# A change to a kernel

A Trainium2 kernel in raw Bass. Each change is traced through the code before it is run; then its result is given, and at the end why.

## The inputs

From the reference program:

~~~python
kernel_name = 'mk_decoder_preln_d1_seqx_r4_a5c9f9'
~~~

The reference program's inputs, by name, type and shape:

~~~text
x: float32 [16, 256, 256]
ctx_1024: float32 [16, 256, 256]
L0_attn_w_qkv: float32 [256, 768]
L0_attn_w_out: float32 [256, 256]
L0_attn_b_out: float32 [256]
L0_xattn_ln_media_w: float32 [256]
L0_xattn_ln_media_b: float32 [256]
L0_xattn_ln_lat_w: float32 [256]
L0_xattn_ln_lat_b: float32 [256]
L0_xattn_Wq: float32 [256, 512]
L0_xattn_Wk: float32 [256, 512]
L0_xattn_Wv: float32 [256, 512]
L0_xattn_Wout: float32 [512, 256]
L0_ffn_Wm: float32 [256, 256]
L0_ffn_bm: float32 [256]
L0_ffn_expert_emb: float32 [32, 16]
L0_ffn_W1: float32 [16, 32, 128]
L0_ffn_b1: float32 [16, 128]
L0_ffn_W2: float32 [16, 128, 32]
L0_ffn_b2: float32 [16, 32]
L0_ffn_Wo: float32 [256, 256]
L0_ffn_bo: float32 [256]
~~~

## The kernel

This version passes the check below. Parts that the changes do not touch are left out, as marked.

~~~python
from contextlib import ExitStack
import numpy as np
import concourse.bass as bass
from concourse import mybir
F32 = mybir.dt.float32
F16 = mybir.dt.float16
ALU = mybir.AluOpType
ACT = mybir.ActivationFunctionType
AX = mybir.AxisListType.X
P = 128
B, S, D = 16, 256, 256
TILES = B * S // P
# ... lines 13 to 18 left out
HF, HD, E, I = 8, 32, 16, 128
CH = 512
CHUNKS = B * S // CH
CT_ = CH // P
class Count:
    def __init__(self, sem, credit):
        self.sem, self.credit = sem, credit
    def at(self, n):
        return n + self.credit
# ... lines 28 to 40 left out
    def sem(self, name, credit=0):
# ... lines 42 to 44 left out
def ln_statistics(nc, dve, env, x, n, mean_var, done, at=0):
# ... lines 46 to 65 left out
def self_attention(nc, X, C, ident, x_raw, c_raw, qk_parts, x_in, context, ident_in, w_qkv, w_out, b_out, rope):
    PAIRS = H1 // 2
    HP = PAIRS // 2
    with Env(nc, "p1") as env:
        wqkv = env.sb("wqkv", [P, 2, 3 * D])
        wrot = env.sb("wrot", [P, 2, 2 * D])
        wout = env.sb("wout", [P, 2, D])
        bout = env.sb("bout", [P, QT, D])
# ... lines 74 to 78 left out
        xn = env.sb("xn", [P, QT, D])
        xnT = env.sb("xnT", [P, 2, S])
# ... lines 81 to 93 left out
        on = env.sb("on", [P, QT, D])
        onT = env.sb("onT", [P, 2, S])
        res = env.sb("res", [P, QT, D])
# ... lines 97 to 105 left out
        xnT_ps = env.sem("xnT_ps")
# ... lines 107 to 110 left out
        hi_ready = env.sem("hi_ready")
        lo_ready = env.sem("lo_ready", 2)
        stored = env.sem("stored", 32)
# ... lines 114 to 139 left out
        def _(sp):
            sp.sem_inc(stored.sem, stored.credit)
# ... lines 142 to 148 left out
            for t in range(QT):
                sp.dma_start(bout[:, t, :], b_out.rearrange("(a n) -> a n", a=1).broadcast_to([P, D])
# ... lines 151 to 155 left out
            def stack(b, n):
                half = n // 2
                pairs = slice(HP * half, HP * half + HP)
                sp.wait_ge(lo_ready.sem, lo_ready.at(4 * b + n + 1))
                sp.dma_start(qk_parts[n], parts[:, n % 2, :, :]).then_inc(stored.sem, 16)
                sp.wait_ge(stored.sem, stored.at(16 * (4 * b + n + 1)))
# ... lines 162 to 174 left out
        def _(dve):
# ... lines 176 to 187 left out
            for half in range(2):
                for k in range(2):
                    src = wqkv[:, k, 0:2 * D].rearrange("p (h j) -> p h j", j=DH1)
# ... lines 191 to 193 left out
            def later_stats(b):
                for t in range(QT):
                    nc.vector.bn_stats(x_raw[:, bass.ds(QT * b + t, 1), :].rearrange("p a s -> p (a s)"),
                                       X[:, bass.ds(QT * b + t, 1), :].rearrange("p a d -> p (a d)"))
            def context_stats(b):
                for t in range(QT):
                    nc.vector.bn_stats(c_raw[:, bass.ds(QT * b + t, 1), :].rearrange("p a s -> p (a s)"),
                                       C[:, bass.ds(QT * b + t, 1), :].rearrange("p a d -> p (a d)"))
            def normalise(b):
                if not isinstance(b, int) or b > 0:
                    dve.wait_ge(xnT_ps.sem, xnT_ps.at(b))
                for t in range(QT):
                    nc.vector.tensor_scalar(xn[:, t, :], X[:, bass.ds(QT * b + t, 1), :].rearrange("p a d -> p (a d)"),
                                            mv[:, bass.ds(QT * b + t, 1), 0:1].rearrange("p a d -> p (a d)"),
                                            rstd[:, bass.ds(QT * b + t, 1)],
                                            ALU.subtract, ALU.mult).then_inc(xn_ready.sem, 1)
# ... lines 210 to 227 left out
            def over_sums(b, a):
# ... lines 229 to 233 left out
                for g in range(2):
                    rows = slice(QT * 4 * g, QT * 4 * (g + 1))
                    cols = slice((2 * a + g) * 4 * DH1, (2 * a + g + 1) * 4 * DH1)
                    ins = nc.vector.tensor_tensor(
                        on[:, :, cols].rearrange("p t (h j) -> p t h j", j=DH1),
# ... lines 239 to 242 left out
            def finish(b):
                dve.wait_ge(out_ps.sem, out_ps.at(b + 1))
                nc.vector.tensor_tensor(res[:], ps_m[:].rearrange("p (t d) -> p t d", t=QT), bout[:], ALU.add
                                        ).then_inc(res_ready.sem, 1)
                dve.wait_ge(res_ready.sem, res_ready.at(b + 1))
                nc.vector.tensor_tensor(X[:, bass.ds(QT * b, QT), :], X[:, bass.ds(QT * b, QT), :], res[:],
                                        ALU.add).then_inc(x_done.sem, 1)
            def body(b, before, more, ahead):
                for u in range(PAIRS):
# ... lines 252 to 254 left out
                    elif before:
                        evacuate_pT(b - 1, PAIRS - 1)
                    if before and u == 2:
                        over_sums(b - 1, 1)
                    if before and u == 4:
                        finish(b - 1)
                    if more and u in ROPE_STEP:
                        rope_mul(b + 1, ROPE_STEP.index(u))
                    if u == 0:
                        context_stats(b)
                    if u == 3 and ahead:
                        normalise(b + 2)
                    if u == 6:
                        over_sums(b, 0)
                    if before and u == 7:
                        dve.wait_ge(x_done.sem, x_done.at(b))
                        later_stats(b - 1)
            normalise(0)
            for n in range(4):
                rope_mul(0, n)
            normalise(1)
# ... lines 276 to 283 left out
            finish(B - 1)
# ... lines 285 to 287 left out
        def _(pool):
            for c in (qk_sum, lo_ready):
                pool.sem_inc(c.sem, c.credit)
            def rope_add(b, n):
                pool.wait_ge(qk_mul.sem, qk_mul.at(4 * b + n + 1))
                pool.wait_ge(lo_ready.sem, lo_ready.at(4 * b + n - 1))
# ... lines 294 to 296 left out
                pool.wait_ge(hi_ready.sem, hi_ready.at(4 * b + n + 1))
                nc.gpsimd.tensor_tensor(parts[:, n % 2, 1, :], qkf[:, n % 2, :], parts[:, n % 2, 0, :], ALU.subtract
                                        ).then_inc(lo_ready.sem, 1)
# ... lines 300 to 303 left out
        def _(act):
# ... lines 305 to 309 left out
            def evacuate_xnT(b):
                act.wait_ge(xnT_ps.sem, xnT_ps.at(b + 1))
                act.wait_ge(v_ps.sem, v_ps.at(b))
                nc.scalar.activation(xnT[:], ps_m[:].rearrange("p (k s) -> p k s", k=2), ACT.Copy
                                     ).then_inc(xnT_ready.sem, 1)
            def high_part(b, n):
                act.wait_ge(qk_sum.sem, qk_sum.at(4 * b + n + 1))
                act.wait_ge(stored.sem, stored.at(16 * (4 * b + n - 1)))
                nc.scalar.activation(parts[:, n % 2, 0, :], qkf[:, n % 2, :], ACT.Copy).then_inc(hi_ready.sem, 1)
            def evacuate_v(b):
                act.wait_ge(v_ps.sem, v_ps.at(b + 1))
                act.wait_ge(o_ps.sem, o_ps.at(4 * b))
                for t in range(QT):
                    ins = nc.scalar.activation(v[:, t, :, 0:DH1],
                                               ps_p[1][:, t * D:(t + 1) * D].rearrange("p (h j) -> p h j", h=H1), ACT.Copy)
# ... lines 325 to 351 left out
            def body(b, before, more):
                load_table(b)
                for u in range(PAIRS):
# ... lines 355 to 357 left out
                    elif before:
                        evacuate_pT(b - 1, PAIRS - 1)
                    if more and u == 0:
                        evacuate_xnT(b + 1)
                    if before and u == 1:
# ... lines 363 to 365 left out
                    if before and u == 3:
# ... lines 367 to 369 left out
                    if more and u - 1 in ROPE_STEP:
                        high_part(b + 1, ROPE_STEP.index(u - 1))
            evacuate_xnT(0)
            for n in range(4):
                high_part(0, n)
# ... lines 375 to 382 left out
        def _(pe):
# ... lines 384 to 386 left out
            def transpose_xn(b):
                pe.wait_ge(xn_ready.sem, xn_ready.at(2 * b + 2))
                pe.wait_ge(on_ready.sem, on_ready.at(2 * b - 3))
                for t in range(QT):
                    for k in range(2):
                        ins = pe.transpose(ps_m[:, k * S + t * P:k * S + (t + 1) * P], xn[:, t, k * P:(k + 1) * P],
                                           ident[:])
                ins.then_inc(xnT_ps.sem, 1)
            def project_qk(b, n):
# ... lines 396 to 400 left out
                col = (n % 2) * D + (n // 2) * P
                for j, w in enumerate((wqkv, wrot)):
                    for k in range(2):
                        ins = pe.matmul(ps_p[n % 2][:, j * S:(j + 1) * S], w[:, k, col:col + P], xnT[:, k, :],
                                        start=(k == 0), stop=(k == 1), skip_group_check=True)
                ins.then_inc(qk_ps.sem, 1)
            def project_v(b):
                pe.wait_ge(qk_mul.sem, qk_mul.at(4 * b + 4))
                for t in range(QT):
                    for k in range(2):
                        ins = pe.matmul(ps_p[1][:, t * D:(t + 1) * D], xnT[:, k, t * P:(t + 1) * P],
                                        wqkv[:, k, 2 * D:3 * D], start=(k == 0), stop=(k == 1), skip_group_check=True)
# ... lines 413 to 433 left out
            def values(b, g):
# ... lines 435 to 439 left out
                for kt in range(2):
                    for j in range(4):
                        h = 4 * g + j
                        ins = pe.matmul(ps_o[32 * j:32 * j + 32, 0:S], v[:, kt, h, :], pT[:, h % 8, kt, :],
                                        start=(kt == 0), stop=(kt == 1), skip_group_check=True)
                ins.then_inc(o_ps.sem, 1)
            def outputs_to_tokens(b, a):
                pe.wait_ge(oT_ready.sem, oT_ready.at(4 * b + 2 * a + 2))
                if a:
                    pe.wait_ge(xnT_ready.sem, xnT_ready.at(min(b + 3, B) if isinstance(b, int) else b + 3))
# ... lines 450 to 463 left out
            def project_out(b):
                pe.wait_ge(onT_ready.sem, onT_ready.at(b + 1))
                for t in range(QT):
                    for k in range(2):
                        ins = pe.matmul(ps_m[:, t * D:(t + 1) * D], onT[:, k, t * P:(t + 1) * P], wout[:, k, :],
                                        start=(k == 0), stop=(k == 1), skip_group_check=True)
                ins.then_inc(out_ps.sem, 1)
            def body(b, before, more):
                for u in range(PAIRS):
# ... lines 473 to 475 left out
                    elif before:
# ... lines 477 to 481 left out
                    if before and u == 1:
                        values(b - 1, 3)
                    if before and u == 2:
                        outputs_to_tokens(b - 1, 1)
                    if before and u == 3:
                        transpose_on(b - 1)
                    if before and u == 4:
                        project_out(b - 1)
                    if u in (3, 5, 7):
                        values(b, u // 2 - 1)
                    if more and u in ROPE_STEP:
                        project_qk(b + 1, ROPE_STEP.index(u))
# ... lines 494 to 507 left out
            project_out(B - 1)
def cross_attention(nc, X, C, ident, x_raw, c_raw, media_w, media_b, lat_w, lat_b, Wq, Wk, Wv, Wout):
    PAIRS = H2 // 2
    KT = KV // P
    with Env(nc, "p2") as env:
# ... lines 513 to 515 left out
        wout = env.sb("wout", [P, PAIRS, D])
# ... lines 517 to 523 left out
        xn = env.sb("xn", [P, 2, QT, D])
# ... lines 525 to 542 left out
        xnT_ps = env.sem("xnT_ps")
# ... lines 544 to 566 left out
        def _(sp):
            for w, src in ((wq, Wq), (wk, Wk), (wv, Wv), (wout, Wout)):
                sp.dma_start(w[:], src.rearrange("(k p) n -> p k n", p=P)).then_inc(loaded.sem, 16)
            for n, src in enumerate((media_w, media_b, lat_w, lat_b)):
# ... lines 571 to 574 left out
        def _(dve):
# ... lines 576 to 578 left out
            for a, raw in enumerate((c_raw, x_raw)):
# ... lines 580 to 595 left out
            def normalise(b):
                for a, src in enumerate((C, X)):
                    for t in range(QT):
                        nc.vector.tensor_scalar(
                            xn[:, a, t, :], src[:, bass.ds(QT * b + t, 1), :].rearrange("p a d -> p (a d)"),
                            mv[:, a, bass.ds(QT * b + t, 1), 0:1].rearrange("p a d -> p (a d)"),
                            rstd[:, bass.ds(TILES * a + QT * b + t, 1)],
                            ALU.subtract, ALU.mult).then_inc(xn_ready.sem, 1)
            def spread_k(b, j):
                dve.wait_ge(k_ps.sem, k_ps.at(4 * b + j + 1))
                dve.wait_ge(s_ps.sem, s_ps.at(16 * (b - 1) + 4 * j + 4))
                for hh in range(2):
                    r = slice(DH2 * hh, DH2 * hh + DH2)
# ... lines 609 to 631 left out
            def later_stats(b):
                for t in range(QT):
                    nc.vector.bn_stats(x_raw[:, bass.ds(QT * b + t, 1), :].rearrange("p a s -> p (a s)"),
                                       X[:, bass.ds(QT * b + t, 1), :].rearrange("p a d -> p (a d)"))
            def finish(b):
                dve.wait_ge(out_ps.sem, out_ps.at(b + 1))
                nc.vector.tensor_tensor(X[:, bass.ds(QT * b, QT), :], X[:, bass.ds(QT * b, QT), :],
                                        ps_m[:].rearrange("p (t d) -> p t d", t=QT), ALU.add).then_inc(x_done.sem, 1)
            def body(b, before, more):
                for u in range(10):
# ... lines 642 to 647 left out
                    if before and u == 1:
                        finish(b - 1)
# ... lines 650 to 653 left out
                    if more and u in (5, 6, 7, 9):
                        spread_k(b + 1, (5, 6, 7, 9).index(u))
                if before:
                    dve.wait_ge(x_done.sem, x_done.at(b))
                    later_stats(b - 1)
            normalise(0)
            for j in range(PAIRS):
                spread_k(0, j)
            normalise(1)
            body(0, False, True)
            normalise(2)
            with dve.Fori(1, B - 2) as b:
                body(b, True, True)
                normalise(b + 2)
            body(B - 2, True, True)
            body(B - 1, True, False)
            finish(B - 1)
# ... lines 671 to 673 left out
        def _(act):
# ... lines 675 to 681 left out
            def evacuate_kvT(b, a):
                act.wait_ge(xnT_ps.sem, xnT_ps.at(2 * b + a + 1))
# ... lines 684 to 711 left out
            def body(b, more):
                for u in range(10):
# ... lines 714 to 723 left out
                    if more and u in (4, 5, 6, 8):
                        evacuate_q(b + 1, (4, 5, 6, 8).index(u))
# ... lines 726 to 734 left out
        def _(pe):
# ... lines 736 to 738 left out
            def transpose_xn(b, a):
                pe.wait_ge(xn_ready.sem, xn_ready.at(4 * b + 2 * a + 2))
                pe.wait_ge(x_done.sem, x_done.at(b - 1))
                pe.wait_ge(kvT_ready.sem, kvT_ready.at(4 * b + 2 * a))
                for t in range(QT):
                    for k in range(2):
                        ins = pe.transpose(ps_m[:, k * S + t * P:k * S + (t + 1) * P], xn[:, a, t, k * P:(k + 1) * P],
                                           ident[:])
                ins.then_inc(xnT_ps.sem, 1)
# ... lines 748 to 760 left out
            def project_v(b, tiles):
                for t in tiles:
# ... lines 763 to 792 left out
            def values(b, j):
# ... lines 794 to 799 left out
                for kt in range(KT):
                    for hh in range(2):
                        h = 2 * j + hh
                        ins = pe.matmul(ps_o[DH2 * hh:DH2 * hh + DH2, 0:S], v[:, kt, h * DH2:(h + 1) * DH2],
                                        pT[:, h % 4, kt, :], start=(kt == 0), stop=(kt == KT - 1), skip_group_check=True)
                ins.then_inc(o_ps.sem, 1)
            def project_out(b):
                pe.wait_ge(oT_ready.sem, oT_ready.at(4 * b + 4))
                pe.wait_ge(kvT_ready.sem, kvT_ready.at(min(4 * b + 8, 4 * B) if isinstance(b, int) else 4 * b + 8))
                for t in range(QT):
                    for j in range(PAIRS):
                        ins = pe.matmul(ps_m[:, t * D:(t + 1) * D], oT[:, j, t * P:(t + 1) * P], wout[:, j, :],
                                        start=(j == 0), stop=(j == PAIRS - 1), skip_group_check=True)
                ins.then_inc(out_ps.sem, 1)
            def body(b, before, more):
                for u in range(8):
# ... lines 816 to 818 left out
                    if before and u == 0:
                        project_out(b - 1)
# ... lines 821 to 840 left out
            project_out(B - 1)
H_SCALE, W_SCALE = 16.0, 256.0
def ffn(nc, X, ident, x_raw, h_parts, gates_t, Wm, bm, expert_emb, rank, W1, b1, W2, b2, Wo, bo, fold_in, out):
# ... lines 844 to 847 left out
    G = CT_ * HF
    with Env(nc, "p3") as env:
        wm = env.sb("wm", [P, 2, D])
# ... lines 851 to 858 left out
        xn = env.sb("xn", [P, CT_, D])
        xnT = env.sb("xnT", [P, 2, CH])
        hf = env.sb("hf", [P, 2, CH])
        hs = env.sb("hs", [P, 2, CH])
        hi = env.sb("hi", [P, 2, CH], F16)
        lo = env.sb("lo", [P, 2, CH], F16)
# ... lines 865 to 870 left out
        gates = env.sb("gates", [P, CT_, HF * E])
        gT = env.sb("gT", [P, CH])
# ... lines 873 to 877 left out
        wo = env.sb("wo", [P, 2, D])
        bob = env.sb("bob", [P, 2, D])
        fold = env.sb("fold", [P, HD])
        hx = env.sb("hx", [K1 + 3, HF, CH], F16)
        gb = env.sb("gb", [P, 2, G4, CH])
        act_out = env.sb("act_out", [P, 8, CH])
        pr = env.sb("pr", [P, 2, G4, CH])
        half = env.sb("half", [P, 2, CH])
        sums = env.sb("sums", [P, 8, CH])
        comb = env.sb("comb", [P, 2, CH])
        y = env.sb("y", [P, 2, 2, D])
        b1f = pr[0:1].rearrange("p a g t -> p a (g t)")
        w1f = sums[0:K1, 0:E * I // CH].rearrange("p a (e i) -> p (a e) i", i=I)
        ps_f = env.psum("f")
        ps_u = [env.psum(f"u{i}") for i in range(4)]
        ps_e = [env.psum(f"e{i}") for i in range(2)]
        ps_y = env.psum("y")
# ... lines 895 to 897 left out
        xnT_ps = env.sem("xnT_ps")
# ... lines 899 to 902 left out
        hi_ready = env.sem("hi_ready")
        lo_ready = env.sem("lo_ready", 2)
        logits_ps = env.sem("logits_ps", 1)
# ... lines 906 to 909 left out
        gT_ready = env.sem("gT_ready", 1)
        hi_stored, lo_stored = env.sem("hi_stored", 16), env.sem("lo_stored", 16)
        gT_stored = env.sem("gT_stored", 16)
# ... lines 913 to 917 left out
        gelu_done = env.sem("gelu_done", 4)
# ... lines 919 to 922 left out
        c_ps = env.sem("c_ps", 2)
        comb_ready = env.sem("comb_ready", 1)
        y_ps = env.sem("y_ps", 2)
        y_part = env.sem("y_part", 1)
        y_ready = env.sem("y_ready")
        y_stored = [env.sem(f"y_stored{i}", 16) for i in range(2)]
        block = env.block()
# ... lines 930 to 935 stand in the diff
            sp.dma_start(wm[:], Wm.rearrange("(k p) n -> p k n", p=P)).then_inc(loaded.sem, 16)
            sp.dma_start(rk[:], rank).then_inc(loaded.sem, 16)
            for m in range(2):
                sp.dma_start(bias[:, m:m + 1], bm[m * P:(m + 1) * P].rearrange("(p a) -> p a", a=1)
                             ).then_inc(loaded.sem, 16)
            for j in range(4):
                sp.dma_start(emb[HD * j:HD * (j + 1), E * j:E * (j + 1)], expert_emb).then_inc(loaded.sem, 16)
            for r in range(3):
                sp.dma_start(w1f[HD * r:HD * (r + 1), :, :], W1.rearrange("e d i -> d e i")).then_inc(w_loaded.sem, 16)
            sp.dma_start(b1f[:, 0, :], b1.rearrange("(a e) i -> a (e i)", a=1)).then_inc(w_loaded.sem, 16)
            sp.dma_start(w2[:], W2.rearrange("e i o -> i e o")).then_inc(w_loaded.sem, 16)
            for j in range(4):
                sp.dma_start(b2c[HD * j:HD * (j + 1), :], b2.rearrange("(g j) o -> j o g", j=4)[j],
                             allow_slow_non_contiguous=True).then_inc(w_loaded.sem, 16)
            sp.dma_start(wo[:], Wo.rearrange("(k p) n -> p k n", p=P)).then_inc(w_loaded.sem, 16)
            for t in range(2):
# ... lines 952 to 957 stand in the diff
                        stored = (hi_stored, lo_stored)[r]
                        sp.wait_ge(stored.sem, stored.at(16 * (c + 1)))
                    sp.dma_start(hx[HD * r:HD * (r + 1), h, :],
                                 h_parts[part][HD * h:HD * (h + 1), bass.ds(CH * c, CH)]).then_inc(hx_loaded[h].sem, 16)
            def load_gates(c, h):
                sp.wait_ge(pr_ready.sem, pr_ready.at(GROUPS * c + G4 * (h - 1)))
                for j in range(4):
                    src = gates_t.rearrange("(h g j) t -> h j g t", h=HF, j=4)[h, j, :, bass.ds(CH * c, CH)]
                    sp.dma_start(gb[HD * j:HD * (j + 1), h % 2, :, :], src.unsqueeze(0).broadcast_to([HD, G4, CH])
                                 ).then_inc(gb_loaded[h % 2].sem, 16)
            ov = out.rearrange("b (t p) d -> p (b t) d", p=P)
# ... lines 969 to 982 stand in the diff
                    if before and h < 2:
# ... lines 984 to 992 stand in the diff
                        store_y(c - 1, h - 5)
            sp.wait_ge(gT_stored.sem, gT_stored.at(16))
            body(0, False, True)
            with sp.Fori(1, CHUNKS - 1) as c:
                body(c, True, True)
            body(CHUNKS - 1, True, False)
            for n in range(2):
                store_y(CHUNKS - 1, n)
            for n in range(2):
                sp.wait_ge(y_stored[n].sem, y_stored[n].at(16 * CHUNKS))
        @block.gpsimd
        def _(pool):
            for c in (lo_ready, sum_ready):
                pool.sem_inc(c.sem, c.credit)
            def low_parts(c):
                for m in range(2):
                    pool.wait_ge(hi_ready.sem, hi_ready.at(2 * c + m + 1))
                    pool.wait_ge(lo_stored.sem, lo_stored.at(16 * c))
                    nc.gpsimd.tensor_tensor(lo[:, m, :], hs[:, m, :], hi[:, m, :], ALU.subtract
                                            ).then_inc(lo_ready.sem, 1)
# ... lines 1013 to 1027 left out
            with pool.Fori(0, CHUNKS - 1) as c:
                body(c, True)
            body(CHUNKS - 1, False)
        @block.vector
        def _(dve):
            for c in (less_max, pr_ready, comb_ready, y_part):
                dve.sem_inc(c.sem, c.credit)
            nc.vector.memset(emb[:], 0.0).then_inc(zeroed.sem, 1)
            for t in range(TILES):
                nc.vector.bn_aggr(mv[:, t, :], x_raw[:, t, :]).then_inc(stats.sem, 1)
            dve.wait_ge(stats.sem, TILES)
            nc.vector.tensor_scalar(var[:], mv[:, :, 1], EPS, None, ALU.add).then_inc(stats.sem, 1)
# ... lines 1040 to 1045 stand in the diff
                                            rstd[:, bass.ds(CT_ * c + t, 1)],
                                            ALU.subtract, ALU.mult).then_inc(xn_ready.sem, 1)
            def wide(a):
                return a.unsqueeze(2).broadcast_to([P, G, E])
            def selected(c, n):
                dve.wait_ge(top_step.sem, top_step.at(TOP * c + n))
            def less_maximum(c):
                logits = ps_f[:].rearrange("p (g e) -> p g e", e=E)
                dve.wait_ge(logits_ps.sem, logits_ps.at(c + 1))
                nc.vector.tensor_reduce(top[:], logits, AX, ALU.max).then_inc(top_step.sem, 1)
                selected(c, 1)
                nc.vector.tensor_tensor(w[:], logits, wide(top[:]), ALU.subtract).then_inc(less_max.sem, 1)
# ... lines 1058 to 1065 left out
            def mark_largest(c, n):
                at = 4 + 6 * n
                src = w_rest if n else w
                nc.vector.tensor_reduce(top[:], src[:], AX, ALU.max).then_inc(top_step.sem, 1)
                selected(c, at + 1)
                nc.vector.tensor_tensor(eq[:], src[:], wide(top[:]), ALU.is_equal).then_inc(top_step.sem, 1)
                selected(c, at + 2)
                nc.vector.tensor_tensor(eq[:], eq[:], rk[:].unsqueeze(1).broadcast_to([P, G, E]), ALU.mult
                                        ).then_inc(top_step.sem, 1)
                selected(c, at + 3)
            def choose(c, n):
                at = 7 + 6 * n
                nc.vector.tensor_reduce(top[:], eq[:], AX, ALU.max).then_inc(top_step.sem, 1)
                selected(c, at + 1)
                nc.vector.tensor_tensor(hot[:, n], eq[:], wide(top[:]), ALU.is_equal).then_inc(top_step.sem, 1)
                selected(c, at + 2)
                if n == 0:
                    nc.vector.scalar_tensor_tensor(w_rest[:].rearrange("p g e -> p (g e)"),
                                                   hot[:, 0].rearrange("p g e -> p (g e)"), -2.0,
                                                   w[:].rearrange("p g e -> p (g e)"), ALU.mult, ALU.add
                                                   ).then_inc(top_step.sem, 1)
                    selected(c, at + 3)
# ... lines 1088 to 1094 left out
            def gate(c, n):
                h, g = divmod(n, G4)
# ... lines 1097 to 1102 left out
            def evacuate_comb(c, q):
                dve.wait_ge(c_ps.sem, c_ps.at(2 * c + q + 1))
                dve.wait_ge(y_ps.sem, y_ps.at(2 * c))
                nc.vector.tensor_copy(comb[:, q, :], ps_y[:]).then_inc(comb_ready.sem, 1)
            def finish(c, n):
                dve.wait_ge(y_ps.sem, y_ps.at(2 * c + n + 1))
                dve.wait_ge(y_stored[n].sem, y_stored[n].at(16 * c))
                nc.vector.tensor_tensor(y[:, n, :, :], ps_y[:].rearrange("p (t d) -> p t d", t=2), bob[:], ALU.add
                                        ).then_inc(y_part.sem, 1)
                dve.wait_ge(y_part.sem, y_part.at(2 * c + n + 1))
                nc.vector.tensor_tensor(y[:, n, :, :], y[:, n, :, :], X[:, bass.ds(CT_ * c + 2 * n, 2), :], ALU.add
                                        ).then_inc(y_ready.sem, 1)
            def body(c, before, more):
# ... lines 1116 to 1140 stand in the diff
            nc.vector.tensor_scalar(b1f[:, 0, :], b1f[:, 0, :], W_SCALE, None, ALU.mult).then_inc(prep.sem, 1)
            nc.vector.memset(hx[K1:K1 + 3, :, :], H_SCALE).then_inc(prep.sem, 1)
            dve.wait_ge(prep.sem, 2)
            for r in range(3):
                nc.vector.tensor_copy(b1p[:, r, :], b1f[:, r % 2, :]).then_inc(prep.sem, 1)
                dve.wait_ge(prep.sem, 3 + 2 * r)
                if r < 2:
                    nc.vector.tensor_tensor(b1f[:, (r + 1) % 2, :], b1f[:, r % 2, :], b1p[:, r, :], ALU.subtract
# ... lines 1149 to 1161 left out
            for n in range(2):
                mark_largest(0, n)
                choose(0, n)
            make_gates(0)
            body(0, False, True)
            with dve.Fori(1, CHUNKS - 1) as c:
                body(c, True, True)
            body(CHUNKS - 1, True, False)
            evacuate_comb(CHUNKS - 1, 1)
            for n in range(2):
# ... lines 1172 to 1178 stand in the diff
            act.wait_ge(loaded.sem, LOADS)
            nc.scalar.activation(bias_s[:], bias[:], ACT.Copy, scale=H_SCALE).then_inc(std_ready.sem, 1)
            act.wait_ge(std_ready.sem, 2)
            def evacuate_xnT(c, k):
                act.wait_ge(xnT_ps.sem, xnT_ps.at(2 * c + k + 1))
                act.wait_ge(h_ps.sem, h_ps.at(2 * c))
                nc.scalar.activation(xnT[:, k, :], ps_f[:], ACT.Copy).then_inc(xnT_ready.sem, 1)
            def evacuate_h(c, m):
                act.wait_ge(h_ps.sem, h_ps.at(2 * c + m + 1))
                act.wait_ge(logits_ps.sem, logits_ps.at(c))
                nc.scalar.activation(hf[:, m, :], ps_f[:], ACT.Identity, bias=bias[:, m:m + 1]).then_inc(hf_ready.sem, 1)
                act.wait_ge(lo_ready.sem, lo_ready.at(2 * c))
                nc.scalar.activation(hs[:, m, :], ps_f[:], ACT.Identity, bias=bias_s[:, m:m + 1], scale=H_SCALE
                                     ).then_inc(hs_ready.sem, 1)
            def high_part(c, m):
# ... lines 1194 to 1213 stand in the diff
                nc.scalar.activation(act_out[:, i % 8, :], ps_u[i % 4][:], ACT.Gelu,
                                     scale=1.0 / (H_SCALE * W_SCALE)).then_inc(gelu_done.sem, 1)
            def body(c, more):
                for n in range(GROUPS):
# ... lines 1218 to 1245 stand in the diff
        @block.tensor
        def _(pe):
            for c in (h_ps, logits_ps, gT_ps, e_ps, c_ps, y_ps):
                pe.sem_inc(c.sem, c.credit)
            def transpose_xn(c, k):
                pe.wait_ge(xn_ready.sem, xn_ready.at(4 * c + 4))
                if k == 0:
                    pe.wait_ge(gT_ready.sem, gT_ready.at(c))
                else:
                    pe.wait_ge(xnT_ready.sem, xnT_ready.at(2 * c + 1))
# ... lines 1256 to 1278 stand in the diff
                for t in range(CT_):
                    ins = pe.transpose(ps_f[:, t * P:(t + 1) * P], gates[:, t, :], ident[:])
                ins.then_inc(gT_ps.sem, 1)
            def up(c, i):
                h, e = divmod(i, E)
                if e == 0:
                    pe.wait_ge(hx_loaded[h].sem, 48 * (c + 1))
                pe.wait_ge(gelu_done.sem, gelu_done.at(HIDDEN * c + i - 3))
                pe.matmul(ps_u[i % 4][:], w1[:, e, :], hx[:, h, :], start=True, stop=True).then_inc(u_ps.sem, 1)
            def down(c, n):
                g = n % G4
                pe.wait_ge(gelu_done.sem, gelu_done.at(HIDDEN * c + 4 * n + 4))
                pe.wait_ge(pr_ready.sem, pr_ready.at(GROUPS * c + n - 1))
                for j in range(4):
                    ins = pe.matmul(ps_e[n % 2][HD * j:HD * (j + 1), :], w2[:, 4 * g + j, :],
                                    act_out[:, (4 * n + j) % 8, :], start=True, stop=True, skip_group_check=True)
                ins.then_inc(e_ps.sem, 1)
            def combine(c, q):
                pe.wait_ge(sum_ready.sem, sum_ready.at(8 * c + 4 * q + 4))
                pe.wait_ge(comb_ready.sem, comb_ready.at(2 * c + q))
                pe.wait_ge(y_part.sem, y_part.at(2 * c))
                for j in range(4):
# ... lines 1301 to 1313 stand in the diff
                    for i in range(4 * n, 4 * n + 4):
                        up(c, i)
                    if n >= 1:
                        down(c, n - 1)
# ... lines 1318 to 1346 stand in the diff
            pe.wait_ge(b1_placed.sem, 48)
            pe.wait_ge(w1_ready.sem, 3)
            body(0, False, True)
            with pe.Fori(1, CHUNKS - 1) as c:
                body(c, True, True)
            body(CHUNKS - 1, True, False)
            down(CHUNKS - 1, GROUPS - 1)
# ... lines 1354 to 1360 stand in the diff
    angle = np.outer(np.arange(S, dtype=np.float32), theta.astype(np.float32)).astype(np.float32)
    angle = np.concatenate([angle, angle], axis=1)[:, p % DH1].T
    sign = np.where(p % DH1 < DH1 // 2, -1.0, 1.0).astype(np.float32)[:, None]
    table = np.concatenate([np.cos(angle), sign * np.sin(angle)], axis=1).astype(np.float32)
    return {
        "ident_in": np.eye(P, dtype=np.float32),
        "rope": (table * np.float32(Q_SCALE)).astype(np.float32),
# ... lines 1368 to 1370 left out
def decoder(nc, x, ctx_1024, w_qkv, w_out, b_out, media_w, media_b, lat_w, lat_b, Wq, Wk, Wv, Wout,
            Wm, bm, expert_emb, W1, b1, W2, b2, Wo, bo, ident_in, rope, rank, fold_in, out):
    qk_parts = nc.dram_tensor("qk_parts", [4, P, 2, S], F16).ap()
    h_parts = nc.dram_tensor("h_parts", [2, D, B * S], F16).ap()
    gates_t = nc.dram_tensor("gates_t", [HF * E, B * S], F32).ap()
    with ExitStack() as ctx:
        X, ident, x_raw = (ctx.enter_context(nc.sbuf_tensor(name, shape, F32)) for name, shape in
                           (("X", [P, TILES, D]), ("ident", [P, P]), ("x_raw", [P, TILES, 6])))
        with nc.sbuf_tensor("C", [P, TILES, D], F32) as C, nc.sbuf_tensor("c_raw", [P, TILES, 6], F32) as c_raw:
            self_attention(nc, X, C, ident, x_raw, c_raw, qk_parts, x, ctx_1024, ident_in, w_qkv, w_out, b_out, rope)
            cross_attention(nc, X, C, ident, x_raw, c_raw, media_w, media_b, lat_w, lat_b, Wq, Wk, Wv, Wout)
        ffn(nc, X, ident, x_raw, h_parts, gates_t, Wm, bm, expert_emb, rank, W1, b1, W2, b2, Wo, bo, fold_in, out)
# ... lines 1383 to 1387 left out
def kernel(**inputs):
# ... lines 1389 to 1396 left out
    args.append(nc.dram_tensor("out_0_dram", (B, S, D), F32, kind="ExternalOutput").ap())
# ... lines 1398 to 1400 left out
~~~

## The check

Each version is built for the chip and then run in the instruction-level simulator with its race detector on. The run must end, and the outputs must be finite and agree with the reference within bounds. A version can fail by a data race, a semaphore race, a deadlock, NaN or inf, wrong values, a read of memory that it has not written, or a refusal by the build. The simulator fills memory that was never written with NaN and refuses most reads of bytes that still belong to an earlier tile. The race detector takes semaphore waits and drains, with what follows from them, as order. Queue order serves between TensorE's matmuls and transposes, except in the row-tile case below; on another engine it does not order a compute instruction's write after an earlier compute instruction's read, whatever the distance. It also counts as data races, when nothing orders them, two engines on one PSUM bank and 32-partition quadrant, reads included; two matmuls from different row tiles of one tiling mode into one bank and quadrant; and two Pool instructions in which different Q7 cores both read or both write the same 16 partitions, the cores being counted from each operand's start partition. A wait on an engine's compute instruction covers its earlier compute instructions. Most reads of SBUF or PSUM bytes last written under another tensor's name are refused, padding included.

## Change 1, to the kernel above

~~~diff
--- before.py
+++ after.py
@@ -930,6 +930,7 @@
         LOADS = 16 * (2 + 2 + 4)
         W_LOADS = 16 * (3 + 1 + 1 + 4 + 1 + 2 + 1)
         TOP = 17
+        OUT_STEPS = (12, 15, 16, 17, 18, 19, 20, 21)
         @block.sync
         def _(sp):
             sp.wait_ge(zeroed.sem, 1)
@@ -952,6 +953,14 @@
                 sp.dma_start(bob[:, t, :], bo.rearrange("(a n) -> a n", a=1).broadcast_to([P, D])
                              ).then_inc(w_loaded.sem, 16)
             sp.dma_start(fold[:], fold_in).then_inc(w_loaded.sem, 16)
+            def store_h(c):
+                for n, (buf, ready, stored) in enumerate(((hi, hi_ready, hi_stored), (lo, lo_ready, lo_stored))):
+                    sp.wait_ge(ready.sem, ready.at(2 * c + 2))
+                    sp.dma_start(h_parts[n].rearrange("(m p) t -> p m t", p=P)[:, :, bass.ds(CH * c, CH)], buf[:]
+                                 ).then_inc(stored.sem, 16)
+            def store_gates(c):
+                sp.wait_ge(gT_ready.sem, gT_ready.at(c + 1))
+                sp.dma_start(gates_t[:, bass.ds(CH * c, CH)], gT[:]).then_inc(gT_stored.sem, 16)
             def load_h(c, h):
                 for r, part in enumerate((0, 1, 0)):
                     if h == 0 and r < 2:
@@ -969,14 +978,16 @@
             def store_y(c, n):
                 sp.wait_ge(y_ready.sem, y_ready.at(2 * c + n + 1))
                 sp.dma_start(ov[:, bass.ds(CT_ * c + 2 * n, 2), :], y[:, n, :, :]).then_inc(y_stored[n].sem, 16)
-            for c in y_stored:
+            for c in (*y_stored, hi_stored, lo_stored, gT_stored):
                 sp.sem_inc(c.sem, c.credit)
             for r in range(3):
                 sp.wait_ge(prep.sem, 3 + 2 * r)
                 sp.dma_start(w1[K1 + r:K1 + r + 1, :, :], b1p[:, r, :].rearrange("a (e i) -> a e i", e=E)
                              ).then_inc(b1_placed.sem, 16)
+            store_h(0)
             for h in range(HF):
                 load_h(0, h)
+            store_gates(0)
             def body(c, before, more):
                 for h in range(HF):
                     load_gates(c, h)
@@ -984,9 +995,11 @@
                         load_h(c, HF - 2 + h)
                     if more and h >= 4:
                         if h == 4:
+                            store_h(c + 1)
                             load_h(c + 1, 0)
                             load_h(c + 1, 1)
                         if h == HF - 1:
+                            store_gates(c + 1)
                             sp.wait_ge(gT_stored.sem, gT_stored.at(16 * (c + 2)))
                         load_h(c + 1, h - 2)
                     if before and h in (5, 6):
@@ -1040,6 +1053,8 @@
             dve.wait_ge(std_ready.sem, 1)
             refine_rsqrt(nc, dve, rstd[:], var[:], ntmp[:], step, 0)
             def normalise(c, tiles):
+                if not isinstance(c, int) or c > 0:
+                    dve.wait_ge(xnT_ps.sem, xnT_ps.at(2 * c))
                 for t in tiles:
                     nc.vector.tensor_scalar(xn[:, t, :], X[:, bass.ds(CT_ * c + t, 1), :].rearrange("p a d -> p (a d)"),
                                             mv[:, bass.ds(CT_ * c + t, 1), 0:1].rearrange("p a d -> p (a d)"),
@@ -1116,25 +1131,23 @@
                 for n in range(GROUPS):
                     gate(c, n)
                     if more:
-                        if n in (0, 1):
-                            if n == 0:
-                                dve.wait_ge(xnT_ps.sem, xnT_ps.at(2 * c + 2))
-                            normalise(c + 1, (2 * n, 2 * n + 1))
-                        if n == 13:
+                        if n == 0:
+                            normalise(c + 1, range(CT_))
+                        if n == 14:
                             less_maximum(c + 1)
-                        if n == 15:
+                        if n == 16:
                             softmax(c + 1)
-                        if n in (17, 20):
-                            mark_largest(c + 1, (n - 17) // 3)
-                        if n in (18, 22):
-                            choose(c + 1, (n - 18) // 4)
-                        if n == 24:
+                        if n in (17, 21):
+                            mark_largest(c + 1, (n - 17) // 4)
+                        if n in (19, 23):
+                            choose(c + 1, (n - 19) // 4)
+                        if n == 25:
                             make_gates(c + 1)
-                    if before and n == 3:
+                    if before and n == 2:
                         evacuate_comb(c - 1, 1)
-                    if before and n in (16, 19):
-                        finish(c - 1, (n - 16) // 3)
-                    if n == 21:
+                    if before and n in (18, 22):
+                        finish(c - 1, (n - 18) // 4)
+                    if n == 24:
                         evacuate_comb(c, 0)
             normalise(0, range(CT_))
             dve.wait_ge(w_loaded.sem, W_LOADS)
@@ -1172,7 +1185,7 @@
                 finish(CHUNKS - 1, n)
         @block.scalar
         def _(act):
-            for c in (gT_ready, hi_stored, lo_stored, gT_stored, gelu_done):
+            for c in (gT_ready, gelu_done):
                 act.sem_inc(c.sem, c.credit)
             act.wait_ge(stats.sem, TILES + 1)
             nc.scalar.activation(rstd[:], var[:], ACT.Sqrt).then_inc(std_ready.sem, 1)
@@ -1194,20 +1207,13 @@
                 act.wait_ge(hs_ready.sem, hs_ready.at(2 * c + m + 1))
                 act.wait_ge(hi_stored.sem, hi_stored.at(16 * c))
                 nc.scalar.activation(hi[:, m, :], hs[:, m, :], ACT.Copy).then_inc(hi_ready.sem, 1)
-            def store_part(c, n):
-                buf, ready, stored = ((hi, hi_ready, hi_stored), (lo, lo_ready, lo_stored))[n]
-                act.wait_ge(ready.sem, ready.at(2 * c + 2))
-                act.dma_start(h_parts[n].rearrange("(m p) t -> p m t", p=P)[:, :, bass.ds(CH * c, CH)], buf[:]
-                              ).then_inc(stored.sem, 16)
             def exponentials(c):
                 act.wait_ge(less_max.sem, less_max.at(c + 1))
                 nc.scalar.activation(w[:], w[:], ACT.Exp).then_inc(exp_done.sem, 1)
-            def store_gates(c):
+            def evacuate_gates(c):
                 act.wait_ge(gT_ps.sem, gT_ps.at(c + 1))
                 act.wait_ge(gT_stored.sem, gT_stored.at(16 * c))
                 nc.scalar.activation(gT[:], ps_f[:], ACT.Copy).then_inc(gT_ready.sem, 1)
-                act.wait_ge(gT_ready.sem, gT_ready.at(c + 1))
-                act.dma_start(gates_t[:, bass.ds(CH * c, CH)], gT[:]).then_inc(gT_stored.sem, 16)
             def gelu(c, i):
                 act.wait_ge(u_ps.sem, u_ps.at(HIDDEN * c + i + 1))
                 act.wait_ge(e_ps.sem, e_ps.at(GROUPS * c + i // 4 - 1))
@@ -1218,28 +1224,23 @@
                     for i in range(4 * n, 4 * n + 4):
                         gelu(c, i)
                     if more:
-                        if n in (3, 5):
-                            evacuate_xnT(c + 1, (n - 3) // 2)
-                        if n in (7, 10):
-                            evacuate_h(c + 1, (n - 7) // 3)
-                        if n in (8, 11):
-                            high_part(c + 1, (n - 8) // 3)
-                        if n == 12:
-                            store_part(c + 1, 0)
-                        if n == 14:
-                            store_part(c + 1, 1)
+                        if n in (1, 3):
+                            evacuate_xnT(c + 1, n // 2)
+                        if n in (7, 11):
+                            evacuate_h(c + 1, n // 4 - 1)
+                        if n in (8, 12):
+                            high_part(c + 1, n // 4 - 2)
+                        if n == 15:
                             exponentials(c + 1)
-                        if n == 26:
-                            store_gates(c + 1)
+                        if n == 27:
+                            evacuate_gates(c + 1)
             for k in range(2):
                 evacuate_xnT(0, k)
             for m in range(2):
                 evacuate_h(0, m)
                 high_part(0, m)
-            store_part(0, 0)
-            store_part(0, 1)
             exponentials(0)
-            store_gates(0)
+            evacuate_gates(0)
             with act.Fori(0, CHUNKS - 1) as c:
                 body(c, True)
             body(CHUNKS - 1, False)
@@ -1256,23 +1257,26 @@
                 for t in range(CT_):
                     ins = pe.transpose(ps_f[:, t * P:(t + 1) * P], xn[:, t, k * P:(k + 1) * P], ident[:])
                 ins.then_inc(xnT_ps.sem, 1)
-            def project_h(c, m, k):
-                if k == 0:
+            def project_h(c, m, part):
+                tok, k = divmod(part, 2)
+                cols = slice(tok * CH // 2, (tok + 1) * CH // 2)
+                if part == 0:
                     pe.wait_ge(xnT_ready.sem, xnT_ready.at(2 * c + 2))
                     if m == 1:
                         pe.wait_ge(hs_ready.sem, hs_ready.at(2 * c + 1))
-                ins = pe.matmul(ps_f[:], wm[:, k, m * P:(m + 1) * P], xnT[:, k, :], start=(k == 0), stop=(k == 1),
+                ins = pe.matmul(ps_f[:, cols], wm[:, k, m * P:(m + 1) * P], xnT[:, k, cols], start=(k == 0), stop=(k == 1),
                                 skip_group_check=True)
-                if k == 1:
+                if part == 3:
                     ins.then_inc(h_ps.sem, 1)
-            def logits(c):
+            def logits(c, tiles):
                 pe.wait_ge(hf_ready.sem, hf_ready.at(2 * c + 2))
                 pe.wait_ge(hs_ready.sem, hs_ready.at(2 * c + 2))
-                for t in range(CT_):
+                for t in tiles:
                     for m in range(2):
                         ins = pe.matmul(ps_f[:, t * P + m * 64:t * P + (m + 1) * 64], hf[:, m, t * P:(t + 1) * P],
                                         emb[:], start=True, stop=True, skip_group_check=True)
-                ins.then_inc(logits_ps.sem, 1)
+                if CT_ - 1 in tiles:
+                    ins.then_inc(logits_ps.sem, 1)
             def transpose_gates(c):
                 pe.wait_ge(top_step.sem, top_step.at(TOP * c + TOP))
                 pe.wait_ge(less_max.sem, less_max.at(c + 1))
@@ -1301,13 +1305,12 @@
                     ins = pe.matmul(ps_y[HD * j:HD * (j + 1), :], fold[:], sums[:, 4 * q + j, :],
                                     start=True, stop=True, skip_group_check=True)
                 ins.then_inc(c_ps.sem, 1)
-            def project_out(c, n, t):
+            def project_out(c, n, t, k):
                 pe.wait_ge(comb_ready.sem, comb_ready.at(2 * c + 2))
                 pe.wait_ge(y_part.sem, y_part.at(2 * c + n))
-                for k in range(2):
-                    ins = pe.matmul(ps_y[:, t * D:(t + 1) * D], comb[:, k, (2 * n + t) * P:(2 * n + t + 1) * P],
-                                    wo[:, k, :], start=(k == 0), stop=(k == 1), skip_group_check=True)
-                if t == 1:
+                ins = pe.matmul(ps_y[:, t * D:(t + 1) * D], comb[:, k, (2 * n + t) * P:(2 * n + t + 1) * P],
+                                wo[:, k, :], start=(k == 0), stop=(k == 1), skip_group_check=True)
+                if t == 1 and k == 1:
                     ins.then_inc(y_ps.sem, 1)
             def body(c, before, more):
                 for n in range(GROUPS):
@@ -1318,29 +1321,27 @@
                     elif before:
                         down(c - 1, GROUPS - 1)
                     if more:
-                        if n in (2, 4):
-                            transpose_xn(c + 1, (n - 2) // 2)
-                        if n in (6, 9):
-                            project_h(c + 1, (n - 6) // 3, 0)
-                        if n in (7, 10):
-                            project_h(c + 1, (n - 7) // 3, 1)
-                        if n == 12:
-                            logits(c + 1)
-                        if n == 25:
+                        if n in (1, 3):
+                            transpose_xn(c + 1, n // 2)
+                        if 4 <= n < 12:
+                            project_h(c + 1, n // 4 - 1, n % 4)
+                        if n in (13, 14):
+                            logits(c + 1, (2 * n - 26, 2 * n - 25))
+                        if n == 27:
                             transpose_gates(c + 1)
-                    if before and n == 3:
+                    if before and n == 2:
                         combine(c - 1, 1)
-                    if before and n in (14, 15, 17, 18):
-                        project_out(c - 1, (n - 14) // 3, (n - 14) % 3)
-                    if n == 20:
+                    if before and n in OUT_STEPS:
+                        project_out(c - 1, *divmod(OUT_STEPS.index(n) // 2, 2), OUT_STEPS.index(n) % 2)
+                    if n == 24:
                         combine(c, 0)
             pe.wait_ge(loaded.sem, LOADS)
             for k in range(2):
                 transpose_xn(0, k)
             for m in range(2):
-                for k in range(2):
-                    project_h(0, m, k)
-            logits(0)
+                for part in range(4):
+                    project_h(0, m, part)
+            logits(0, range(CT_))
             transpose_gates(0)
             pe.wait_ge(w_loaded.sem, W_LOADS)
             pe.wait_ge(prep.sem, 2)
@@ -1354,7 +1355,8 @@
             combine(CHUNKS - 1, 1)
             for n in range(2):
                 for t in range(2):
-                    project_out(CHUNKS - 1, n, t)
+                    for k in range(2):
+                        project_out(CHUNKS - 1, n, t, k)
 def constants():
     p = np.arange(P)
     theta = np.float32(1.0) / np.float32(10000.0) ** (np.arange(0, DH1, 2, dtype=np.float32) / np.float32(DH1))
~~~

### Trace

1. Hunks in order.
 - `OUT_STEPS` lists eight PE steps: 12, 15, 16, 17, 18, 19, 20, 21.
 - SP gains `store_h` and `store_gates` (reading `hi`, `lo`, `gT`; DRAM `h_parts`, `gates_t`; semaphores `hi_stored`, `lo_stored`, `gT_stored`), the credits of those three, and calls in the prologue and at `h == 4` and `h == HF - 1`.
 - DVE `normalise` takes in the `xnT_ps` wait, and the DVE schedule moves: `less_maximum` 14, `softmax` 16, `mark_largest` 17/21, `choose` 19/23, `make_gates` 25, `evacuate_comb` 2 and 24, `finish` 18/22.
 - ACT loses its DMAs and three credits; `evacuate_gates` keeps the copy. Its steps become 1/3, 7/11, 8/12, 15, 27.
 - PE: `project_h` is cut into four parts of `ps_f`, `logits` into two calls, `project_out` into single matmuls on `ps_y`. Steps become 1/3, 4–11, 13/14, 27, 2, `OUT_STEPS`, 24.
 - The epilogue calls `project_out` with `k`.

2. Constants. `HF*E` = 128 hidden groups per chunk, four to a step, so `GROUPS` is 32. `CHUNKS` = 8, `CT_` = 4. The loop runs c = 1..6, with c = 0 and c = 7 outside it.

3. Do the moved credits still come before their waits? SP runs `for c in (*y_stored, hi_stored, lo_stored, gT_stored)` after its weight loads, whose only printed wait is `zeroed`, raised early by DVE. ACT's `high_part(0, m)` waits for 16, the credit. The DMA in `store_h(0)` needs `hi_ready` at 2, so both waits have passed before its increments can start. `lo_stored` follows the same way through `lo_ready`, and `gT_stored` through `gT_ready`.

4. The removed ACT waits are `ready.at(2 * c + 2)` and `gT_ready.at(c + 1)`. Both reappear on SP before the corresponding DMA. Reuse of `hi`, `lo`, `gT` stays behind `hi_stored.at(16 * c)`, `lo_stored.at(16 * c)` and `gT_stored.at(16 * c)`. SP reaches HBM from SBUF over HWDGE, with no cast, so the operands are legal.

5. Can SP stall the gates? At `h == 4` it has issued `load_gates(c, 4)`, covering groups 16–19, and then waits in `store_h(c + 1)` for ACT step 12 and Pool. Those need only earlier groups. At `h == 7`, `load_gates(c, 7)` goes out before `store_gates(c + 1)` waits for ACT step 27, so groups 28–31 are loaded. Nothing closes a cycle here.

6. Split PSUM groups. `project_h` part 0 (tok 0, k 0) starts, part 1 accumulates, and part 2 starts on the other half of `ps_f`. A matmul with `first_mm` clears the written bits of the whole bank on the 32-partition quadrants it writes, not its data, by the Trainium skill's PSUM page. Part 1 has already completed its half, so nothing is lost. `project_out` runs t0k0, t0k1, t1k0, t1k1 on `ps_y`, by the same argument; the matmuls between them go to `ps_u`, `ps_e` and `ps_f`.

7. The `ps_f` chain for c = 0, preparing chunk 1. DVE step 0 runs `gate(0, 0)`, then `normalise(1)`. PE step 1 issues `down(0, 0)` before `transpose_xn(1, 0)`, so DVE can get there. ACT 1 copies, PE 3 transposes, ACT 3 copies, PE 4–7 project, ACT 7 evacuates, PE 8 waits `hs_ready`, PE 11 ends, ACT 11 evacuates, PE 13/14 make logits. DVE 14 needs `down(0, 14)`, issued at PE 15, and logits are already made. ACT 15 waits for DVE 14 after its own gelus; of ACT, `down(0, 14)` needs only group 14's gelus. DVE 25 needs PE 26, and PE 27 transposes the gates. The order holds.

8. General rule of the two bodies. PE step n issues `up(c, 4n..4n+3)`, then `down(c, n - 1)`, then the extra work. DVE step n issues `gate(c, n)`, then the extra work. The body of `gate` is left out. Printed lines fix its place, though: `down(c, n)` writes `ps_e[n % 2]` and waits `pr_ready.at(GROUPS * c + n - 1)`, the count after gate n−2, while `gelu` counts `e_ps` once per `down`. Gate n therefore consumes the result of `down(c, n)`, which PE issues at step n + 1. Extra DVE work at step d can be reached only if PE passes `down` at step d + 1.

9. Test `finish` against that. For c ≥ 1, DVE calls `finish(c - 1, 0)` at step 18, after `gate(c, 18)`, so PE must have issued `down(c, 18)` at PE step 19. On PE, `OUT_STEPS.index(18)` is 4, so step 18 gives `divmod(2, 2)` = (1, 0) and k = 0: `project_out(c - 1, 1, 0, 0)`. It waits `y_part.at(2 * (c - 1) + 1)`.

10. Numbers for c = 1. `y_part` has credit 1, so the wait is for 2. Before it the semaphore holds the credit, 1; chunk 0's body had `before` false, so no `finish` has run. The only increments are `.then_inc(y_part.sem, 1)` in `finish`, and the first of these is in `finish(0, 0)` at DVE step 18. PE at step 18 has issued `down(1, 17)` and then waits. DVE finishes gate 17 and sits in `gate(1, 18)`, whose operand comes from `down(1, 18)`, behind PE's wait. PE waits on DVE and DVE on PE.

11. Could another order save it? Both queues are in program order, and within PE step 18 `down(c, n - 1)` is `down(1, 17)`, not 18. The earlier version placed `finish` 0 at DVE 16 and its dependent `project_out` at PE 17, after `down(c, 16)`: exactly the one-step gap the new 18/18 lacks. ACT does not help, since it does not raise `y_part`.

12. The other moved pairs keep the gap. `finish(c - 1, 1)` at DVE 22 needs PE 23, before `combine(c, 0)` at PE 24. `combine(c - 1, 1)` at PE 2 waits for `comb_ready` from DVE 24 of the chunk before. `project_out` at PE 12 needs `evacuate_comb` at DVE 2. `finish` 0 itself gets its `y_ps` from PE step 17. In the c = 0 body none of the `before` branches run, so that chunk gets through.

13. Weighing. The one fault found is certain on every schedule: the first loop trip, c = 1, should stop with PE at `project_out(0, 1, 0, 0)` and DVE at gate 18. No earlier race or wrong value shows in the printed lines. The remaining doubt is the unseen body of `gate`, which the counts in `down` and `gelu` pin closely. The forecast is a deadlock.

Verdict before the run: it deadlocks (chance of passing: 4 in 100).

### Result

The version deadlocked.

~~~text
DeadlockException: Deadlock detected!
simulate(): machine quiescent with 10 timeline(s) still parked — deadlock:
  Core 0: PE waits for DVE, DVE waits for PE.
  The program has branches, so an instruction said to be still to come may never run.
  Core 0: PE is stuck at I-8202 (Matmult, kernel.py:1311): p3_y_part (Sem211) is 1 and must be >= 2. DVE I-5655 (TensorTensor, kernel.py:1125) would add 1, but comes 3 instructions after I-5646, where DVE is stuck; 5 more instructions would add to it.
  Core 0: DVE is stuck at I-5646 (TensorScalarPtr, kernel.py:1116): p3_e_ps (Sem204) is 52 and must be >= 53. PE I-7683 (Matmult, kernel.py:1297) adds 1 on each pass of its loop, and PE is stuck in that loop at I-8202; 64 more instructions would add to it.
  Core 0: SP is stuck at I-9212 (FusedRegOps, just before kernel.py:980): p3_y_ready (Sem212) is 0 and must be >= 1. DVE I-5657 (TensorTensor, kernel.py:1128) would add 1, but comes 5 instructions after I-5646, where DVE is stuck; 5 more instructions would add to it.
  Core 0: PL is stuck at I-5065 (RegisterAlu, just before kernel.py:1029): p3_pr_ready (Sem205) is 58 and must be >= 60. DVE I-5421 (TensorScalarPtr, kernel.py:1116) adds 1 on each pass of its loop, and DVE is stuck in that loop at I-5646; 63 more instructions would add to it.
  Core 0: ACT is stuck at I-6419 (RegisterAlu, just before kernel.py:1220): p3_u_ps (Sem202) is 204 and must be >= 205. PE I-7655 (Matmult, kernel.py:1291)
~~~

## Trying a fix

Steps 9 and 10 found it: PE holds at `p3_y_part` 1, needing 2, while DVE needs `p3_e_ps` 53 for gate 18. The first `finish` must run before gate 18; DVE step 17 supplies that and keeps the split PE schedule.

~~~diff
--- before.py
+++ after.py
@@ -1146,6 +1146,6 @@
                     if before and n == 2:
                         evacuate_comb(c - 1, 1)
-                    if before and n in (18, 22):
-                        finish(c - 1, (n - 18) // 4)
+                    if before and n in (17, 22):
+                        finish(c - 1, (n - 17) // 5)
                     if n == 24:
                         evacuate_comb(c, 0)
~~~

DVE step 17 needs only `down(c, 17)`, which PE issues before `project_out(c - 1, 1, 0, 0)` in step 18, and PE step 17 has already raised `y_ps`. The indices stay 0 and 1, and the second `finish` still precedes `combine(c, 0)`. The counts are unchanged. The remaining risk is a race or a wait in left-out lines, such as the Pool body, that only a later chunk would show; the printed chains look sound. Chance of passing: 90 in 100.

The patched version passed the check.

The run confirms that the patched version ends, with no race or wrong value reported; it was not run on a chip. The patch cures the fault and gives up nothing but the `finish` placement at 18. "must run before gate 18" is false: `project_out` after `down(c, 18)` in PE step 19 would serve too. "needs only `down(c, 17)`" is false as well: `mark_largest` waits `top_step` and `finish` waits `y_stored[n]`. No other printed place needs mending.

## Why change 1 failed

The deciding rule comes from the code: what DVE does after gate d can release PE only from step d + 1, behind `down(c, d)`. Before the change `finish` 0 stood at DVE 16 and its dependent `project_out` at PE 17, which kept that gap.

A chip would be harmed too (not run): the Trainium skill has MATMULs start in program order and VectorE strictly FIFO, and lists unsatisfiable semaphore waits as a cause of hangs.

The trace in hindsight. Steps 9 and 10 decided it, and they hold. Step 8 rested on the left-out body of `gate`; the message settles it, with DVE stuck on `p3_e_ps`. It also confirms that chunk 0's body got through. Step 2 is false for ACT and Pool: their loops are `Fori(0, CHUNKS - 1)`, so they run c = 0..6 with only c = 7 outside; on SP, DVE and PE the loop runs c = 1..6 as stated, and the deadlock does not turn on this.

The waits of SP, Pool and ACT in the message are consequences, consistent with step 5 finding no cycle through SP. The trace named no second fault, and the patched version passed with none showing. That run also bears out step 12 for the pairs left where the change put them.

To carry over. When steps of two interleaved engine schedules are renumbered, recheck each cross-engine pair: here work placed after DVE's gate d may be awaited by PE only after `down(c, d)`, which PE issues in step d + 1.
